# A change to a kernel

A Trainium2 kernel in raw Bass. Each change is traced through the code before it is run; then its result is given, and at the end why.

## The inputs

From the reference program:

~~~python
kernel_name = 'mk_xattn_ffn_d1_seqx_r4_71cc5c'
~~~

The reference program's inputs, by name, type and shape:

~~~text
x: float32 [4, 1024, 256]
ctx_768: float32 [4, 64, 192]
L0_xattn_Wq: float32 [256, 1024]
L0_xattn_Wk: float32 [192, 1024]
L0_xattn_Wv: float32 [192, 1024]
L0_xattn_Wo: float32 [1024, 256]
L0_xattn_bo: float32 [256]
L0_ffn_gate_w: float32 [8, 256]
L0_ffn_gate_b: float32 [8]
L0_ffn_w1: float32 [8, 256, 352]
L0_ffn_b1: float32 [8, 352]
L0_ffn_w3: float32 [8, 256, 352]
L0_ffn_b3: float32 [8, 352]
L0_ffn_w2: float32 [8, 352, 256]
L0_ffn_b2: float32 [8, 256]
L0_ffn_sw1: float32 [256, 352]
L0_ffn_sb1: float32 [352]
L0_ffn_sw3: float32 [256, 352]
L0_ffn_sb3: float32 [352]
L0_ffn_sw2: float32 [352, 256]
L0_ffn_sb2: float32 [256]
~~~

## The kernel

This version passes the check below. Parts that the changes do not touch are left out, as marked.

~~~python
from contextlib import ExitStack
import concourse.bass as bass
from concourse import mybir
F32 = mybir.dt.float32
F32R = mybir.dt.float32r
BF16 = mybir.dt.bfloat16
I32 = mybir.dt.int32
ALU = mybir.AluOpType
ACT = mybir.ActivationFunctionType
AX = mybir.AxisListType
P = 128
BANK = 512
PADS = P
LN_EPS = 1e-5
LOWEST = -3.0e38
def wait(eng, sem, n):
    if not isinstance(n, int) or n > 0:
        eng.wait_ge(sem, n)
def xattn_moe(nc, x, ctx, Wq, Wk, Wv, Wo, bo, gate_w, gate_b, w1, b1, w3, b3, w2, b2,
              sw1, sb1, sw3, sb3, sw2, sb2, out):
    B, N, D = x.shape
    _, NK, DC = ctx.shape
    INNER = Wq.shape[1]
    DH = 64
    HEADS = INNER // DH
    E, _, H = w1.shape
    TOP = 2
    T = B * N
    NT = T // P
    TPB = N // P
    KD = D // P
    HK = HEADS * NK
    NJ = INNER // P
    BK = B * NK
    KC = [(0, P), (P, DC - P)]
    SCALE = DH ** -0.5
# ... lines 37 to 53 stand in the diff
    def tiles_of(rows):
        return rows[0:T, :].rearrange("(b p j) d -> p b j d", p=P, j=TPB)
    x_tiles = tiles_of(x.rearrange("b n d -> (b n) d"))
    out_tiles = tiles_of(out)
    xn2_dram = nc.dram_tensor("xn2_scratch", [T + PADS, D], F32, kind="Internal").ap()
    acc_dram = [nc.dram_tensor(f"acc{i}_scratch", [T + PADS, D], F32, kind="Internal").ap() for i in range(2)]
    slots_dram = nc.dram_tensor("slots_scratch", [BLOCKS * P, 2], I32, kind="Internal").ap()
    xn2_tiles = tiles_of(xn2_dram)
    acc_tiles = [tiles_of(a) for a in acc_dram]
    stack = ExitStack()
    with stack:
        def sb(name, shape, dt, on=stack):
            return on.enter_context(nc.sbuf_tensor(name, shape, dt))
        def sem(name):
            return stack.enter_context(nc.semaphore(name))
# ... lines 69 to 79 left out
        pre = ExitStack()
# ... lines 81 to 89 left out
        yrow = sb("yrow", [P, YRING, D], F32)
        ws13h = sb("ws13h", [P, KD, 2 * H], F32R)
        ws2h = sb("ws2h", [P, KH, D], F32R)
        raw = ExitStack()
# ... lines 94 to 96 left out
        ws13l = sb("ws13l", [P, KD, 2 * H], F32R)
        ws2l = sb("ws2l", [P, KH, D], F32R)
        bs13 = sb("bs13", [P, 2 * H], F32)
        init = ExitStack()
# ... lines 101 to 111 stand in the diff
        wkl = sb("wkl", [P, 2, INNER], F32R, pre)
# ... lines 113 to 124 stand in the diff
        xTl = sb("xTl", [P, 2, D], F32R, att)
        st1 = sb("st1", [P, 2, 6], F32, att)
        mv1 = sb("mv1", [P, 2, 2], F32, att)
        rs1 = sb("rs1", [P, 2, 2], F32, att)
        nm1 = sb("nm1", [P, 2, 1], F32, att)
        pre = ExitStack()
        raw = ExitStack()
# ... lines 132 to 156 left out
        marked = sb("marked", [P, TOP, 8, E], F32, att)
        mark = sb("mark", [P, TOP, 8, E], F32, att)
        score = sb("score", [P, 8, E], F32, att)
        biased = sb("biased", [P, 8, E], F32, att)
        chosen = sb("chosen", [P, 8 + 1, E], BF16, att)
# ... lines 162 to 167 stand in the diff
        math = ExitStack()
        sb("below_math", [P, (E - 2) * KD * 2 * H], F32, math)
        rest_marked = sb("rest_marked", [P, TOP, NREST, E], F32, math)
        rest_mark = sb("rest_mark", [P, TOP, NREST, E], F32, math)
# ... lines 172 to 177 left out
        passed8 = sb("passed8", [P, NU, E], F32, math)
        begin8 = sb("begin8", [P, NU, E], F32, math)
        units = sb("units", [P, 4, NU], F32, math)
        sums8 = sb("sums8", [P, 3, E], F32, math)
# ... lines 182 to 196 stand in the diff
        hid = sb("hid", [P, 2, H3], F32)
        hTh = sb("hTh", [P, H3], F32R)
        hTl = sb("hTl", [P, H3], F32R)
        uv = sb("uv", [P, 2, H], F32)
        logits = sb("logits", [P, NT, E], F32)
        tri = sb("tri", [P, P], BF16)
# ... lines 203 to 209 left out
        ps = stack.enter_context(nc.psum_tensor("ps", [P, 8, BANK], F32))
        def f32(ap):
            return ap.bitcast(F32)
# ... lines 213 to 236 left out
        pad2_zero = sem("pad2_zero")
        const_ok = sem("const_ok")
        table_out = sem("table_out")
        zero_out = sem("zero_out")
# ... lines 241 to 255 left out
        xTl_ok = sem("xTl_ok")
# ... lines 257 to 267 left out
        O_ok = sem("O_ok")
# ... lines 269 to 276 left out
        xn2_out = sems("xn2_out")
# ... lines 278 to 280 left out
        lg_ok = sem("lg_ok")
        rt = sem("rt")
        rt_sub = sem("rt_sub")
        rt_exp = sem("rt_exp")
        chosen_ok = sem("chosen_ok")
        rank_ok = sem("rank_ok")
        slot_ok = sem("slot_ok")
        eid_ok = sem("eid_ok")
        rank_copied = sem("rank_copied")
        empty_raw = sem("empty_raw")
# ... lines 291 to 298 stand in the diff
        gather_in = [sem(f"gather_in{i}") for i in range(RING)]
        X_ok = sem("X_ok")
# ... lines 301 to 305 left out
        h_ok = sem("h_ok")
        H_ok = sem("H_ok")
# ... lines 308 to 317 stand in the diff
        out_ok = sem("out_ok")
        all_out = sem("all_out")
        y_out = sems("y_out")
        NALL = NT + NU
        def steps(n, lead, lag, body, begun=None):
            for s in range(-lead if begun is None else begun, n + lag):
                body(s, s % 2)
# ... lines 325 to 330 left out
        LAG = 4
        def unit_steps(eng, body, begun=0):
            r0 = (R0 + LAG + RING) // RING * RING
            r1 = r0 + (R1 - r0) // RING * RING
            for s in range(begun, r0):
                body(s, s % RING)
            loop(eng, r0, r1, lambda s, m: body(s, m, True), RING)
            for s in range(r1, NALL + LAG):
# ... lines 339 to 346 stand in the diff
            return len([i for i in range(NALL) if not R0 <= i < R1 and i < t and i % RING == t % RING])
        def has(t, n):
            return not isinstance(t, int) or 0 <= t < n
# ... lines 350 to 370 left out
        def _(sp):
            def tile_step(s, par):
                t = s + 3
                if has(t, NT):
                    wait(sp, xn_ok, t - 1)
                    sp.dma_start(xin[:, (par + 1) % 2, :], x_tiles[:, t // TPB, t % TPB, :]).then_inc(x_in[(par + 1) % 2], 16)
                t = s - 5
                if has(t, NT):
                    wait(sp, xn2_ok, t + 1)
                    sp.dma_start(xn2_tiles[:, t // TPB, t % TPB, :], xn2[:, (par + 1) % 2, :]).then_inc(xn2_out[(par + 1) % 2], 16)
                t = s - 4
                if has(t, NT):
                    wait(sp, x2_ok, t + 1)
                    sp.dma_start(acc_tiles[0][:, t // TPB, t % TPB, :], x2[:, par, :]).then_inc(x2_out[par], 16)
                t = s - 2
                if has(t, NT):
                    wait(sp, x2_ok, t - 1)
                    sp.dma_start(xres[:, par, :], x_tiles[:, t // TPB, t % TPB, :]).then_inc(xres_in[par], 16)
# ... lines 389 to 402 left out
            sp.dma_start(bs13[:, 0:H], sb1.rearrange("(a d) -> a d", a=1).to_broadcast([P, H])).then_inc(small_in, 16)
            sp.dma_start(bs13[:, H:2 * H], sb3.rearrange("(a d) -> a d", a=1).to_broadcast([P, H])).then_inc(small_in, 16)
            sp.dma_start(ws13[:, :, 0:H], sw1.rearrange("(k p) h -> p k h", p=P)).then_inc(sw_in, 16)
            sp.dma_start(ws13[:, :, H:2 * H], sw3.rearrange("(k p) h -> p k h", p=P)).then_inc(sw_in, 16)
            sp.wait_ge(raw2_zero, 1)
            sp.dma_start(ws2[:, 0:KH - 1, :], sw2[0:(KH - 1) * P, :].rearrange("(c p) d -> p c d", p=P)).then_inc(sw_in, 16)
            sp.dma_start(ws2[0:HR, KH - 1, :], sw2[(KH - 1) * P:H, :]).then_inc(sw_in, 16)
            sp.dma_start(ws2[HR:HR + 1, KH - 1, :], sb2.rearrange("(a d) -> a d", a=1)).then_inc(sw_in, 16)
# ... lines 411 to 447 stand in the diff
                                 b[e, :].rearrange("(a h) -> a h", a=1).to_broadcast([P, H])).then_inc(b13_in, 16)
            def unit_slots(u):
# ... lines 450 to 472 stand in the diff
            sp.wait_ge(Y_ok, R1)
# ... lines 474 to 480 stand in the diff
                    sp.dma_start(sums[:, i, q, :, :], acc_tiles[i][:, b, j:j + QUAD, :]).then_inc(sums_in[q], 16)
            for q in range(NT // QUAD):
                b, j = divmod(q * QUAD, TPB)
                sp.wait_ge(out_ok, q + 1)
                sp.dma_start(out_tiles[:, b, j:j + QUAD, :], sums[:, 0, q, :, :]).then_inc(all_out, 16)
            sp.wait_ge(all_out, 16 * (NT // QUAD))
        @block.gpsimd
        def _(pool):
# ... lines 489 to 492 left out
            pool.memset(ws2[:, KH - 1, :], 0.0).then_inc(raw2_zero, 1)
# ... lines 494 to 496 left out
            pool.iota(record[:, :, :, 0].rearrange("p (b j) k -> p b j k", j=TPB), pattern=[[N, B], [1, TPB], [0, TOP]], base=0,
                      channel_multiplier=TPB).then_inc(const_ok, 1)
# ... lines 499 to 503 left out
            def tile_step(s, par):
                t = s + 1
                if has(t, NT):
                    p = (par + 1) % 2
                    wait(pool, mv1_ok, t + 1)
                    wait(pool, xn_ok, t - 1)
                    pool.tensor_tensor(rs1[:, p, 0:1], mv1[:, p, 1:2], eps[:, :], ALU.add).then_inc(eps1_ok, 1)
                    wait(pool, eps1_ok, t + 1)
                    pool.tensor_tensor(rs1[:, p, 1:2], rs1[:, p, 0:1], minus_half[:, :], ALU.pow).then_inc(rstd1_ok, 1)
                    wait(pool, rstd1_ok, t + 1)
                    pool.tensor_scalar(nm1[:, p, :], mv1[:, p, 0:1], rs1[:, p, 1:2], -1.0, ALU.mult,
                                       ALU.mult).then_inc(nm1_ok, 1)
                t = s - 5
                if has(t, NT):
                    p = (par + 1) % 2
                    wait(pool, mv2_ok, t + 1)
                    wait(pool, xn2_ok, t - 1)
                    pool.tensor_tensor(rs2[:, p, 0:1], mv2[:, p, 1:2], eps[:, :], ALU.add).then_inc(eps2_ok, 1)
                    wait(pool, eps2_ok, t + 1)
                    pool.tensor_tensor(rs2[:, p, 1:2], rs2[:, p, 0:1], minus_half[:, :], ALU.pow).then_inc(rstd2_ok, 1)
                    wait(pool, rstd2_ok, t + 1)
                    pool.tensor_scalar(nm2[:, p, :], mv2[:, p, 0:1], rs2[:, p, 1:2], -1.0, ALU.mult,
                                       ALU.mult).then_inc(nm2_ok, 1)
                t = s - 2
                if has(t, NT):
                    p = par
                    wait(pool, inv_ok, t + 1)
                    heads = prob[:, p, :].rearrange("p (h k) -> p h k", k=NK)
                    pool.tensor_tensor(heads, heads, hinv[:, p, :].unsqueeze(2).to_broadcast([P, HEADS, NK]),
                                       ALU.mult).then_inc(norm_ok, 1)
# ... lines 534 to 537 left out
            for c, (kind, j) in enumerate(w_plan):
                if (kind, j) == ("V", 1):
                    pool.wait_ge(bo_hi, 1)
                    pool.tensor_tensor(bol[0:1, :], bo_row[0:1, :], f32(boh[0:1, :]), ALU.subtract).then_inc(bo_lo, 1)
# ... lines 542 to 549 left out
            pool.memset(yrow[:, :, :], 0.0).then_inc(zero_ok, 1)
            pool.memset(ones[:, :], 1.0).then_inc(const_ok, 1)
            pool.memset(tri[:, :], 1.0).then_inc(const_ok, 1)
# ... lines 553 to 555 left out
            pool.iota(unit_no[:, :], pattern=[[1, NU]], base=0, channel_multiplier=0, allow_small_or_imprecise_dtypes=True).then_inc(const_ok, 1)
            pool.iota(carry[:, :], pattern=[[T, E]], base=0, channel_multiplier=0, allow_small_or_imprecise_dtypes=True).then_inc(const_ok, 1)
            pool.iota(region[:, :], pattern=[[T, E]], base=0, channel_multiplier=0, allow_small_or_imprecise_dtypes=True).then_inc(const_ok, 1)
            pool.memset(chosen[:, 8, :], 0.0).then_inc(const_ok, 1)
            pool.wait_ge(const_ok, 14)
            pool.affine_select(out=tri[:, :], in_=tri[:, :], compare_op=ALU.is_gt, fill=0.0, base=0,
                               pattern=[[1, P]], channel_multiplier=-1).then_inc(const_ok, 1)
            pool.affine_select(out=upto[:, :, :], in_=upto[:, :, :], compare_op=ALU.is_ge, fill=0.0, base=0,
                               pattern=[[1, E], [-1, E]], channel_multiplier=0).then_inc(const_ok, 1)
            def scatter_record(t, k):
                wait(pool, scat_out[k], 16 * t)
                pool.indirect_dma_start(slots_dram, bass.IndirectOffsetOnAxis(ap=slot[:, k, t:t + 1], axis=0),
                                        record[:, t, k, :], None).then_inc(scat_out[k], 16)
            def begin_step(s, par):
                tile_step(s, par)
                for g, (a, b) in enumerate(GROUPS):
                    t = a + s - (b + 6 + STAGES)
                    if a <= t < b:
# ... lines 574 to 579 stand in the diff
                if s == 4:
                    pool.tensor_tensor(ws13l[:, 1, :], ws13[:, 1, :], f32(ws13h[:, 1, :]), ALU.subtract).then_inc(sw_lo, 1)
                if s == 5:
                    pool.wait_ge(sw_hi, 2)
                    pool.tensor_tensor(ws2l[:, :, :], ws2[:, :, :], f32(ws2h[:, :, :]), ALU.subtract).then_inc(sw_lo, 1)
            pool.wait_ge(table_out, 16)
            steps(NT, 1, 5, begin_step, begun=1)
            for half in xn2_out + x2_out:
# ... lines 588 to 597 stand in the diff
                    scatter_record(t, k)
            def gather(u):
                m = (R0 + u) % RING
                pool.wait_ge(slots_in[u % RING], 16 * (u // RING) + 16)
                pool.wait_ge(X_ok, R0 + u - RING + 1)
                pool.indirect_dma_start(xrow[:, m, :], None, xn2_dram,
                                        bass.IndirectOffsetOnAxis(ap=slots[:, u, 0:1], axis=0)).then_inc(gather_in[m], 16)
            def scatter_add(u):
# ... lines 606 to 608 left out
                pool.indirect_dma_start(acc_dram[u % 2], bass.IndirectOffsetOnAxis(ap=slots[:, u, 0:1], axis=0),
                                        yrow[:, m % YRING, :], None, compute_op=ALU.add).then_inc(y_out[u % 2], 16)
            ahead = RING - 2
# ... lines 612 to 618 stand in the diff
                    gather(u + ahead)
        @block.scalar
        def _(act):
            def tile_step(s, par):
                t = s - 6
                if has(t, NT):
# ... lines 625 to 627 left out
                    act.activation(xn2T[:, p, :], ps[:, 0, 0:D], ACT.Copy).then_inc(xn2T_ok, 1)
                t = s - 5
                if has(t, NT):
# ... lines 631 to 633 left out
                    wait(act, xn2_out[p], before(t))
# ... lines 635 to 672 left out
            def high(kind, j):
                if j < NJ:
                    for sem_in, n in {"K": ((wk_in, 32),), "V": ((wv_in, 32),), "O": ((wo_in, 16),)}[kind]:
                        act.wait_ge(sem_in, n)
                    for out_, in_ in zip(w_pieces(kind, j, "high"), w_pieces(kind, j, "raw")):
                        last = act.activation(out_, in_, ACT.Copy)
                    last.then_inc(pre_w_hi, 1)
            for c, (kind, j, i) in enumerate(plan):
                bank = ps[:, c % 8, :]
# ... lines 682 to 705 left out
                elif kind == "V":
                    if j == 0:
# ... lines 708 to 710 left out
                        act.activation(boh[0:1, :], bo_row[0:1, :], ACT.Copy).then_inc(bo_hi, 1)
# ... lines 712 to 719 left out
                else:
                    leave(c, Uh[:, 2 * i:2 * i + 2, j, :], bank.rearrange("p (b d) -> p b d", b=2)).then_inc(pre_act, 1)
# ... lines 722 to 724 left out
            def zero_rows(rows):
                act.dma_start(rows, yrow[:, 0:rows.shape[1], :]).then_inc(zero_out, 16)
            def begin_step(s, par):
# ... lines 728 to 757 stand in the diff
                    if is_routed(t, routed):
# ... lines 759 to 770 stand in the diff
                if has(t, NALL):
                    p = m % 2
                    wait(act, X_ok, t + 1)
                    wait(act, UV_ok, t - 1)
                    act.activation(uxTh[:, p, :], ps[:, 0, 0:D], ACT.Copy).then_inc(uxTh_ok, 1)
                t = s - 3
                if has(t, NALL):
                    wait(act, H_ok, t + 1)
                    wait(act, Y_ok, t)
                    act.activation(hTh[:, :], ps[:, 5, 0:H3], ACT.Copy).then_inc(hTh_ok, 1)
                t = s - 2
                if has(t, NALL):
# ... lines 783 to 792 stand in the diff
            def heads(ap):
                return ap.rearrange("p (h k) -> p h k", k=NK)
            linked = [0]
            def link(ins):
                linked[0] += 1
                ins.then_inc(rt, 1)
                dve.wait_ge(rt, linked[0])
            def route(stage, g, a, b, marked, mark, score, biased, chosen, v, rank):
                n = b - a
                def over_e(ap):
                    return ap.unsqueeze(2).to_broadcast([P, n, E])
                def over_t(ap):
                    return ap.unsqueeze(1).to_broadcast([P, n, E])
                def best(k):
                    link(dve.tensor_reduce(v[:, 3, :], biased, AX.X, ALU.max))
                    link(dve.tensor_tensor(marked[:, 0, :, :], biased, over_e(v[:, 3, :]), ALU.is_ge))
                    link(dve.tensor_tensor(marked[:, 0, :, :], marked[:, 0, :, :], over_t(pref[:, :]), ALU.mult))
                    link(dve.tensor_reduce(v[:, 3, :], marked[:, 0, :, :], AX.X, ALU.max))
                    link(dve.tensor_tensor(mark[:, k, :, :], marked[:, 0, :, :], over_e(v[:, 3, :]), ALU.is_equal))
                if stage == 0:
                    link(dve.tensor_reduce(v[:, 0, :], logits[:, a:b, :], AX.X, ALU.max))
                    dve.tensor_tensor(marked[:, 0, :, :], logits[:, a:b, :], over_e(v[:, 0, :]), ALU.subtract).then_inc(rt_sub, 1)
                elif stage == 1:
                    dve.wait_ge(rt_exp, g + 1)
                    link(dve.tensor_reduce(v[:, 1, :], score, AX.X, ALU.add))
                    link(dve.reciprocal(v[:, 2, :], v[:, 1, :]))
                    link(dve.tensor_tensor(score, score, over_e(v[:, 2, :]), ALU.mult))
                    link(dve.tensor_tensor(biased, score, over_t(gateb_bc[:, :]), ALU.add))
                elif stage == 2:
                    best(0)
                elif stage == 3:
                    link(dve.scalar_tensor_tensor(out=biased, in0=mark[:, 0, :, :], scalar=LOWEST, in1=biased,
                                                  op0=ALU.mult, op1=ALU.add))
                    best(1)
                elif stage == 4:
                    dve.tensor_tensor(chosen[:, 0:n, :], mark[:, 0, :, :], mark[:, 1, :, :], ALU.add).then_inc(chosen_ok, 1)
                    link(dve.tensor_tensor(marked, mark, score.unsqueeze(1).to_broadcast([P, TOP, n, E]), ALU.mult))
                    link(dve.tensor_reduce(record[:, a:b, :, 1].rearrange("p t k -> p k t").bitcast(F32), marked, AX.X, ALU.add))
                else:
                    link(dve.tensor_tensor(biased, rank[:, 0:n, :], over_t(carry[:, :]), ALU.add))
                    link(dve.tensor_tensor(carry[:, :], rank[:, n, :], carry[:, :], ALU.add))
                    link(dve.tensor_tensor(marked, mark, biased.unsqueeze(1).to_broadcast([P, TOP, n, E]), ALU.mult))
                    link(dve.tensor_reduce(v[:, 4:6, :], marked, AX.X, ALU.add))
                    dve.tensor_copy(slot[:, :, a:b], v[:, 4:6, :]).then_inc(slot_ok, 1)
            def tile_step(s, par):
# ... lines 838 to 858 left out
                if has(t, NT):
# ... lines 860 to 867 left out
                    dve.tensor_tensor(heads(prob[:, p, 0:HS * NK]), scores[:, 0:HS, :],
                                      hmax[:, p, 0:HS].unsqueeze(2).to_broadcast([P, HS, NK]),
                                      ALU.subtract).then_inc(sub_ok, 1)
                t = s
                if has(t, NT):
# ... lines 873 to 875 left out
                    dve.tensor_tensor(xTl[:, p, :], ps[:, 0, 0:D], f32(xTh[:, p, :]), ALU.subtract).then_inc(xTl_ok, 1)
                t = s - 3
                if has(t, NT):
                    p = (par + 1) % 2
                    for h in range(2):
                        cols = slice(h * BANK, (h + 1) * BANK)
                        wait(dve, pTh_ok, 2 * t + h + 1)
                        dve.tensor_tensor(pTl[:, p, cols], ps[:, 3 + h, :], f32(pTh[:, p, cols]),
                                          ALU.subtract).then_inc(pTl_ok, 1)
# ... lines 885 to 891 stand in the diff
                    wait(dve, O_ok, t + 1)
                    wait(dve, xres_in[p], before(t) + 16)
                    wait(dve, x2_out[p], before(t))
                    wait(dve, xn2_ok, t - 1)
                    dve.tensor_tensor(x2[:, p, :], ps[:, 5, 0:D], xres[:, p, :], ALU.add).then_inc(x2_ok, 1)
# ... lines 897 to 902 left out
            dve.tensor_scalar(empty[:, :, 0], empty[:, :, 0], P - 1, T, ALU.bitwise_and, ALU.bitwise_or).then_inc(empty_ok, 1)
# ... lines 904 to 912 left out
            for c, (kind, j, i) in enumerate(plan):
                bank = ps[:, c % 8, :]
# ... lines 915 to 941 left out
            def begin_step(s, par):
                tile_step(s, par)
                for g, (a, b) in enumerate(GROUPS):
                    stage = s - (b + 6)
                    if stage == 0 and g == 0:
                        dve.wait_ge(const_ok, 16)
# ... lines 948 to 964 stand in the diff
                    wait(dve, uxTh_ok, t + 1)
                    wait(dve, UV_ok, t - 1)
                    dve.tensor_tensor(uxTl[:, p, :], ps[:, 0, 0:D], f32(uxTh[:, p, :]), ALU.subtract).then_inc(uxTl_ok, 1)
                t = s - 3
                if has(t, NALL):
                    wait(dve, hTh_ok, t + 1)
                    wait(dve, Y_ok, t)
                    dve.tensor_tensor(hTl[:, :], ps[:, 5, 0:H3], f32(hTh[:, :]), ALU.subtract).then_inc(hTl_ok, 1)
                t = s - 1
                if has(t, NALL):
# ... lines 975 to 983 left out
                    wait(dve, z_ok, t)
                    dve.tensor_tensor(uv[:, :, :], ps[:, 1 + 2 * p:3 + 2 * p, 0:H], bias, ALU.add).then_inc(bias_ok, 1)
# ... lines 986 to 993 stand in the diff
                    dve.wait_ge(sums_in[q], 32)
                    if q < NA // QUAD:
                        dve.tensor_tensor(both[0], both[0], both[1], ALU.add).then_inc(out_ok, 1)
                    else:
                        z0 = (q - NA // QUAD) * QUAD
                        dve.tensor_tensor(both[0], both[0], both[1], ALU.add).then_inc(sums_ok, 1)
                        dve.wait_ge(sums_ok, q - NA // QUAD + 1)
# ... lines 1001 to 1013 stand in the diff
            def rest(stage):
                route(stage, len(GROUPS), REST[0], REST[1], rest_marked[:, :, :, :], rest_mark[:, :, :, :], rest_score[:, :, :],
                      rest_biased[:, :, :], rest_chosen[:, :, :], rest_v[:, :, :],
                      ps[:, 7, 0:(NREST + 1) * E].rearrange("p (t e) -> p t e", e=E))
# ... lines 1018 to 1020 left out
            dve.wait_ge(rank_ok, len(GROUPS) + 1)
# ... lines 1022 to 1025 left out
            passed, begun, local, block_no = (units[:, i, :] for i in range(4))
# ... lines 1027 to 1048 left out
        def _(pe):
# ... lines 1050 to 1058 left out
            for c, (kind, j, i) in enumerate(plan):
                cols = slice(j * P, (j + 1) * P)
                bank = ps[:, c % 8, :]
# ... lines 1062 to 1082 left out
                else:
                    pe.wait_ge(pre_w_lo, w_number["O", j] + 1)
                    pe.wait_ge(pre_dve, number["V", j, 0] + 1)
                    for b in range(2):
# ... lines 1087 to 1089 left out
                        if j == 0:
                            pe.wait_ge(bo_lo, 1)
                            pe.matmul(bank[:, b * D:(b + 1) * D], head0[0:1, :], boh[0:1, :], start=False, stop=False)
                            last = pe.matmul(bank[:, b * D:(b + 1) * D], head0[0:1, :], bol[0:1, :], start=False, stop=True)
                last.then_inc(pre_pe, 1)
            pe.wait_ge(pre_act, NPRE)
# ... lines 1096 to 1102 stand in the diff
                                     chosen[:, t:t + 1, :].to_broadcast([P, n - t, E]), start=False, stop=(t == n - 1),
                                     skip_group_check=True)
                return last
            def tile_step(s, par):
# ... lines 1107 to 1113 left out
                if has(t, NT):
                    wait(pe, xTl_ok, t + 1)
# ... lines 1116 to 1126 left out
                if has(t, NT):
                    scores(t, (par + 1) % 2, 1).then_inc(S_ok, 1)
                t = s
                if has(t, NT):
                    p = par
                    wait(pe, xn_ok, t + 1)
                    wait(pe, xTl_ok, t)
                    wait(pe, lg_ok, t - 5)
# ... lines 1135 to 1138 left out
                if has(t, NT):
                    p = (par + 1) % 2
                    wait(pe, norm_ok, t + 1)
                    for h in range(2):
                        wait(pe, pTl_ok, 2 * t + h - 1)
                        for i in range(NJ // 2):
                            j = h * (NJ // 2) + i
                            last = pe.transpose(ps[:, 3 + h, i * P:(i + 1) * P], prob[:, p, j * P:(j + 1) * P], ident[:, :])
                        last.then_inc(PT_ok, 1)
                for g, (a, b) in enumerate(GROUPS):
                    if s == b + 6 + STAGES - 1:
                        pe.wait_ge(chosen_ok, g + 1)
                        pe.wait_ge(xTl_ok, s + 1)
                        ranks(0, chosen, b - a).then_inc(rank_ok, 1)
                t = s - 4
                if has(t, NT):
                    p = par
                    b = t // TPB
                    wait(pe, pTl_ok, 2 * t + 2)
                    wait(pe, x2_ok, t)
                    product(ps[:, 5, 0:D],
                            lambda k, part: (pTh, pTl)[part][:, p, k * P:(k + 1) * P],
                            lambda k, part: (Uh, Ul)[part][:, bass.ds(b, 1), k, :].rearrange("p a d -> p (a d)"),
                            NJ).then_inc(O_ok, 1)
                t = s - 5
                if has(t, NT):
                    p = (par + 1) % 2
                    wait(pe, xn2_ok, t + 1)
                    wait(pe, lg_ok, t)
                    wait(pe, xTl_ok, s + 1 if has(s, NT) else NT)
                    for g, (a, b) in enumerate(GROUPS):
                        if s == b + 6 + STAGES - 1:
                            pe.wait_ge(rank_copied, g + 1)
# ... lines 1172 to 1175 left out
            def unit_step(s, m, routed=None):
# ... lines 1177 to 1179 left out
                    return parts[part][:, bass.ds(e, 1), k, cols].rearrange("p a n -> p (a n)")
                e_uv = e_y = None
# ... lines 1182 to 1188 stand in the diff
                    if e_uv is None:
                        both = pe.value_load(step_experts[0:1, bass.ds(s - R0, 1)], min_val=0, max_val=E * E - 1)
                    e_y = both // E
                t = s - 4
                if has(t, NALL):
                    p = m % 2
                    wait(pe, hTl_ok, t + 1)
# ... lines 1196 to 1202 stand in the diff
                    product(ps[:, 6 + p, 0:D],
                            lambda k, part: (hTh, hTl)[part][:, k * P:(k + 1) * P],
                            lambda k, part: weights(w2s, e_y, k, part, slice(0, D)), KH).then_inc(Y_ok, 1)
                t = s
                if has(t, NALL):
                    if is_routed(t, routed):
                        wait(pe, gather_in[m], 16 * ((t - R0) // RING) + 16)
# ... lines 1210 to 1260 left out
~~~

## The check

Each version is built for the chip and then run in the instruction-level simulator with its race detector on. The run must end, and the outputs must be finite and agree with the reference within bounds. A version can fail by a data race, a semaphore race, a deadlock, NaN or inf, wrong values, a read of memory that it has not written, or a refusal by the build. The simulator fills memory that was never written with NaN and refuses most reads of bytes that still belong to an earlier tile. The race detector takes semaphore waits and drains, with what follows from them, as order. Queue order serves between TensorE's matmuls and transposes, except in the row-tile case below; on another engine it does not order a compute instruction's write after an earlier compute instruction's read, whatever the distance. It also counts as data races, when nothing orders them, two engines on one PSUM bank and 32-partition quadrant, reads included; two matmuls from different row tiles of one tiling mode into one bank and quadrant; and two Pool instructions in which different Q7 cores both read or both write the same 16 partitions, the cores being counted from each operand's start partition. A wait on an engine's compute instruction covers its earlier compute instructions. Most reads of SBUF or PSUM bytes last written under another tensor's name are refused, padding included.

## Change 1, to the kernel above

~~~diff
--- before.py
+++ after.py
@@ -37,17 +37,18 @@
     HS = 8
     H3 = 3 * P
     KH = H3 // P
+    EARLY13, EARLY2 = 5, 6
     HR = H - (KH - 1) * P
     NU = TOP * NT + E - 1
     RING = 8
     YRING = 4
     QUAD = 4
-    NA = 20
+    NA = 16
     NB = NT - NA
     R0, R1 = NA, NA + NU
-    GROUPS = ((0, 8), (8, 16))
-    REST = (16, NT)
-    NREST = NT - 16
+    GROUPS = ((0, 8), (8, 16), (16, 22))
+    REST = (22, NT)
+    NREST = NT - 22
     STAGES = 6
     BLOCKS = E * NT + E
     assert HK == 2 * BANK and BK == 2 * P and D == 2 * P and NK == 64 and HR < P
@@ -101,11 +102,11 @@
         empty = sb("empty", [P, BLOCKS, 2], I32, init)
         init.close()
         att = ExitStack()
-        Ah = sb("Ah", [P, B, KD, HK], F32R, att)
-        Al = sb("Al", [P, B, KD, HK], F32R, att)
         pre = ExitStack()
+        sb("A_of_batch0", [P, 2 * KD * HK], F32, pre)
         wq_sb = sb("wq_sb", [P, KD, INNER], F32, pre)
         wkh = sb("wkh", [P, 2, INNER], F32R, pre)
+        sb("A_of_batch1", [P, 2 * KD * HK], F32, pre)
         raw = ExitStack()
         wk_raw = sb("wk_raw", [P, 2, INNER], F32, raw)
         raw.close()
@@ -113,12 +114,14 @@
         wqTh = sb("wqTh", [P, 2, D], F32R, pre)
         wqTl = sb("wqTl", [P, 2, D], F32R, pre)
         kTh = sb("kTh", [P, 2, 2, BK], F32R, pre)
+        sb("A_of_batch2", [P, 2 * KD * HK], F32, pre)
         kTl = sb("kTl", [P, 2, 2, BK], F32R, pre)
         ctx_sb = sb("ctx_sb", [P, 2, DC], F32, pre)
         zeros = sb("zeros", [P, 2 * 2 * BK], F32, pre)
         pre.close()
-        Uh = sb("Uh", [P, B, NJ, D], F32R, att)
-        Ul = sb("Ul", [P, B, NJ, D], F32R, att)
+        AU = sb("AU", [P, B, 4, KD * HK], F32R, att)
+        Ah, Al = (AU[:, :, i, :].rearrange("p b (k n) -> p b k n", k=KD) for i in (0, 1))
+        Uh, Ul = (AU[:, :, i, :].rearrange("p b (j d) -> p b j d", j=NJ) for i in (2, 3))
         xin = sb("xin", [P, 2, D], F32, att)
         xn = sb("xn", [P, 2, D], F32, att)
         xTh = sb("xTh", [P, 2, D], F32R, att)
@@ -162,6 +165,15 @@
         rank = sb("rank", [P, 8 + 1, E], F32, att)
         gv = sb("gv", [P, 6, 8], F32, att)
         att.close()
+        raw = ExitStack()
+        w13_raw = sb("w13_raw", [P, E, KD, 2 * H], F32, raw)
+        w2_raw = sb("w2_raw", [P, E, KH, D], F32, raw)
+        raw.close()
+        tail = ExitStack()
+        zrow = sb("zrow", [P, NB, D], F32, tail)
+        tail.close()
+        w13l = sb("w13l", [P, E, KD, 2 * H], F32R)
+        w2l = sb("w2l", [P, E, KH, D], F32R)
         tail = ExitStack()
         sums = sb("sums", [P, 2, NT // QUAD, QUAD, D], F32, tail)
         tail.close()
@@ -182,15 +194,6 @@
         math.close()
         w13h = sb("w13h", [P, E, KD, 2 * H], F32R)
         w2h = sb("w2h", [P, E, KH, D], F32R)
-        raw = ExitStack()
-        w2_raw = sb("w2_raw", [P, E, KH, D], F32, raw)
-        w13_raw = sb("w13_raw", [P, E, KD, 2 * H], F32, raw)
-        raw.close()
-        w2l = sb("w2l", [P, E, KH, D], F32R)
-        tail = ExitStack()
-        zrow = sb("zrow", [P, NB, D], F32, tail)
-        tail.close()
-        w13l = sb("w13l", [P, E, KD, 2 * H], F32R)
         b13 = sb("b13", [P, E, 2 * H], F32)
         uxTh = sb("uxTh", [P, 2, D], F32R)
         uxTl = sb("uxTl", [P, 2, D], F32R)
@@ -291,8 +294,10 @@
         empty_ok = sem("empty_ok")
         scat_out = [sem(f"scat_out{k}") for k in range(TOP)]
         slots_in = [sem(f"slots_in{i}") for i in range(RING)]
-        raw_in = [sem(f"raw_in{e}") for e in range(E)]
-        w_hi = sem("w_hi")
+        raw13_in = [sem(f"raw13_in{e}") for e in range(E)]
+        raw2_in = [sem(f"raw2_in{e}") for e in range(E)]
+        w13_hi = sem("w13_hi")
+        w2_hi = sem("w2_hi")
         w_lo = sem("w_lo")
         b13_in = sem("b13_in")
         xrow_in = [sem(f"xrow_in{i}") for i in range(RING)]
@@ -308,10 +313,9 @@
         hTh_ok = sem("hTh_ok")
         hTl_ok = sem("hTl_ok")
         Y_ok = sem("Y_ok")
-        x2_in = [sem(f"x2_in{i}") for i in range(YRING)]
-        sum_row_ok = sem("sum_row_ok")
+        shared_row_ok = sem("shared_row_ok")
         y_ok = sem("y_ok")
-        sum_row_out = [sem(f"sum_row_out{i}") for i in range(YRING)]
+        shared_row_out = [sem(f"shared_row_out{i}") for i in range(YRING)]
         z_row_ok = sem("z_row_ok")
         sums_in = [sem(f"sums_in{q}") for q in range(NT // QUAD)]
         sums_ok = sem("sums_ok")
@@ -339,8 +343,6 @@
                 body(s, s % RING)
         def is_routed(t, routed):
             return R0 <= t < R1 if isinstance(t, int) else routed
-        def is_shared(t, routed):
-            return has(t, NALL) and not is_routed(t, routed)
         def shared_tile(t):
             return t if t < R0 else t - NU
         def loads_before(t):
@@ -411,37 +413,40 @@
             tile_step(-1, 1)
             sp.wait_ge(pre_pe, NPRE)
             sp.wait_ge(pre_dve, NPRE)
-            steps(NT, 3, 5, tile_step, begun=0)
+            def load_w13(e):
+                sp.wait_ge(O_ok, TPB if e < EARLY13 else 2 * TPB)
+                sp.dma_start(w13_raw[:, e, :, 0:H], w1[e, :, :].rearrange("(k p) h -> p k h", p=P)).then_inc(raw13_in[e], 16)
+                sp.dma_start(w13_raw[:, e, :, H:2 * H], w3[e, :, :].rearrange("(k p) h -> p k h", p=P)).then_inc(raw13_in[e], 16)
+            def load_w2(e):
+                sp.wait_ge(pad2_zero, 1 if e < EARLY2 else 2)
+                sp.dma_start(w2_raw[:, e, 0:KH - 1, :], w2[e, 0:(KH - 1) * P, :].rearrange("(c p) d -> p c d", p=P)).then_inc(raw2_in[e], 16)
+                sp.dma_start(w2_raw[0:HR, e, KH - 1, :], w2[e, (KH - 1) * P:H, :]).then_inc(raw2_in[e], 16)
+                sp.dma_start(w2_raw[HR:HR + 1, e, KH - 1, :], b2[e, :].rearrange("(a d) -> a d", a=1)).then_inc(raw2_in[e], 16)
+            def begin_step(s, par):
+                tile_step(s, par)
+                if s in (13, 14, 15, 16, 17):
+                    load_w13(s - 13)
+                if s in (21, 22, 23):
+                    load_w13(s - 16)
+                if 24 <= s < 24 + EARLY2:
+                    load_w2(s - 24)
+                if s in (31, 32):
+                    load_w2(s - 25)
+                if s == 20:
+                    for half in xn2_out:
+                        sp.wait_ge(half, 16 * RING // 2)
+                    for t in range(RING):
+                        shared_x(t)
             def shared_x(t):
                 m, i = t % RING, shared_tile(t)
                 wait(sp, X_ok, t - RING + 1)
                 sp.dma_start(xrow[:, m, :], xn2_tiles[:, i // TPB, i % TPB, :]).then_inc(xrow_in[m], 16)
-            def shared_x2(t):
-                m = t % YRING
-                wait(sp, sum_row_out[m], 16 * (t // YRING))
-                sp.dma_start(yrow[:, m, :], acc_tiles[0][:, t // TPB, t % TPB, :]).then_inc(x2_in[m], 16)
-            def shared_sum(t):
-                m = t % YRING
-                sp.wait_ge(sum_row_ok, t + 1)
-                sp.dma_start(acc_tiles[0][:, t // TPB, t % TPB, :], yrow[:, m, :]).then_inc(sum_row_out[m], 16)
+            steps(NT, 3, 5, begin_step, begun=0)
             for half in xn2_out + x2_out:
                 sp.wait_ge(half, before(NT))
-            sp.wait_ge(zero_out, 176)
-            for t in range(RING):
-                shared_x(t)
-                if t < YRING:
-                    shared_x2(t)
             sp.wait_ge(O_ok, NT)
             sp.wait_ge(lg_ok, NT)
             sp.wait_ge(x2_ok, NT)
-            for e in range(E):
-                sp.dma_start(w13_raw[:, e, :, 0:H], w1[e, :, :].rearrange("(k p) h -> p k h", p=P)).then_inc(raw_in[e], 16)
-                sp.dma_start(w13_raw[:, e, :, H:2 * H], w3[e, :, :].rearrange("(k p) h -> p k h", p=P)).then_inc(raw_in[e], 16)
-                sp.dma_start(w2_raw[:, e, 0:KH - 1, :], w2[e, 0:(KH - 1) * P, :].rearrange("(c p) d -> p c d", p=P)).then_inc(raw_in[e], 16)
-                if e == 0:
-                    sp.wait_ge(pad2_zero, 1)
-                sp.dma_start(w2_raw[0:HR, e, KH - 1, :], w2[e, (KH - 1) * P:H, :]).then_inc(raw_in[e], 16)
-                sp.dma_start(w2_raw[HR:HR + 1, e, KH - 1, :], b2[e, :].rearrange("(a d) -> a d", a=1)).then_inc(raw_in[e], 16)
             for e in range(E):
                 for i, b in enumerate((b1, b3)):
                     sp.dma_start(b13[:, e, i * H:(i + 1) * H],
@@ -450,23 +455,12 @@
                 wait(sp, slots_in[u % RING], 16 * (u // RING))
                 row = sp.value_load(unit_row[0:1, u:u + 1], min_val=0, max_val=(BLOCKS - 1) * P)
                 sp.dma_start(slots[:, u, :], slots_dram[bass.ds(row, P), :]).then_inc(slots_in[u % RING], 16)
-            for s in range(4, NA + LAG + 1):
-                if s == NA - 4:
-                    sp.wait_ge(eid_ok, 1)
-                    for half in scat_out:
-                        sp.wait_ge(half, 16 * NT)
-                    for u in range(RING):
-                        unit_slots(u)
-                t = s + 4
-                if RING <= t < NA:
-                    shared_x(t)
-                t = s - 5
-                if 0 <= t < NA:
-                    shared_sum(t)
-                t = s - 2
-                if YRING <= t < NA:
-                    shared_x2(t)
-            for u in range(RING, NU):
+            for t in range(RING, NA):
+                shared_x(t)
+            sp.wait_ge(eid_ok, 1)
+            for half in scat_out:
+                sp.wait_ge(half, 16 * NT)
+            for u in range(NU):
                 unit_slots(u)
             for t in range(R1, NALL):
                 shared_x(t)
@@ -474,7 +468,7 @@
             sp.wait_ge(y_out[0], 16 * len(range(0, NU, 2)))
             sp.wait_ge(y_out[1], 16 * len(range(1, NU, 2)))
             for m in range(YRING):
-                sp.wait_ge(sum_row_out[m], 16 * len(range(m, NA, YRING)))
+                sp.wait_ge(shared_row_out[m], 16 * len(range(m, NA, YRING)))
             for q in range(NT // QUAD):
                 b, j = divmod(q * QUAD, TPB)
                 for i in range(2):
@@ -574,6 +568,12 @@
                         pool.wait_ge(slot_ok, g + 1)
                         for k in range(TOP):
                             scatter_record(t, k)
+                if s == 22:
+                    pool.wait_ge(O_ok, 2 * TPB)
+                    pool.memset(w2_raw[:, 0:EARLY2, KH - 1, :], 0.0).then_inc(pad2_zero, 1)
+                if s == 30:
+                    pool.wait_ge(O_ok, 3 * TPB)
+                    pool.memset(w2_raw[:, EARLY2:E, KH - 1, :], 0.0).then_inc(pad2_zero, 1)
                 if s == 3:
                     pool.wait_ge(sw_hi, 1)
                     pool.tensor_tensor(ws13l[:, 0, :], ws13[:, 0, :], f32(ws13h[:, 0, :]), ALU.subtract)
@@ -588,10 +588,14 @@
                 pool.wait_ge(half, before(NT))
             pool.wait_ge(O_ok, NT)
             pool.wait_ge(lg_ok, NT)
-            pool.memset(w2_raw[:, :, KH - 1, :], 0.0).then_inc(pad2_zero, 1)
             pool.memset(hid[:, :, H:H3], 0.0).then_inc(hid_one, 1)
             pool.wait_ge(hid_one, 1)
             pool.memset(hid[:, :, H:H + 1], 1.0).then_inc(hid_one, 1)
+            for g, (a, b) in enumerate(GROUPS):
+                pool.wait_ge(slot_ok, g + 1)
+                for t in range(max(a, a + NT + 5 - (b + 6 + STAGES)), b):
+                    for k in range(TOP):
+                        scatter_record(t, k)
             pool.wait_ge(slot_ok, len(GROUPS) + 1)
             for t in range(*REST):
                 for k in range(TOP):
@@ -612,7 +616,7 @@
             for u in range(ahead):
                 gather(u)
             for m in range(YRING):
-                pool.wait_ge(sum_row_out[m], 16 * len(range(m, NA, YRING)))
+                pool.wait_ge(shared_row_out[m], 16 * len(range(m, NA, YRING)))
             for u in range(NU):
                 scatter_add(u)
                 if u + ahead < NU:
@@ -728,30 +732,43 @@
                 for g, (a, b) in enumerate(GROUPS):
                     if s == b + 6 + 1:
                         act.wait_ge(rt_sub, g + 1)
-                        act.activation(score[:, :, :], marked[:, 0, :, :], ACT.Exp).then_inc(rt_exp, 1)
+                        act.activation(score[:, 0:b - a, :], marked[:, 0, 0:b - a, :], ACT.Exp).then_inc(rt_exp, 1)
                 tile_step(s, par)
+                if 31 <= s < 31 + EARLY13:
+                    high13(s - 31)
                 if s == 1:
                     act.wait_ge(sw_in, 80)
                     act.activation(ws13h[:, :, :], ws13[:, :, :], ACT.Copy).then_inc(sw_hi, 1)
                 if s == 2:
                     act.activation(ws2h[:, :, :], ws2[:, :, :], ACT.Copy).then_inc(sw_hi, 1)
-                if s < 9:
-                    zero_rows(acc_dram[1].rearrange("(p n) d -> p n d", p=P)[:, 4 * s:min(4 * s + 4, NT + 1), :])
-                if s in (9, 10):
-                    zero_rows((acc_dram[0], xn2_dram)[s - 9][T:T + PADS, :].unsqueeze(1))
+                if s < NB // QUAD:
+                    b, j = divmod(NA + s * QUAD, TPB)
+                    zero_rows(acc_tiles[1][:, b, j:j + QUAD, :])
+                if 8 <= s < 11:
+                    zero_rows((acc_dram[0], xn2_dram, acc_dram[1])[s - 8][T:T + PADS, :].unsqueeze(1))
+            def high13(e):
+                act.wait_ge(raw13_in[e], 32)
+                if e < EARLY13:
+                    act.wait_ge(O_ok, 3 * TPB)
+                if e == E - 2:
+                    act.wait_ge(eid_ok, 1)
+                for k in range(KD):
+                    act.activation(w13h[:, e, k, :], w13_raw[:, e, k, :], ACT.Copy).then_inc(w13_hi, 1)
+            def high2(e):
+                act.wait_ge(raw2_in[e], 48)
+                flat = [a[:, e, :, :].rearrange("p c d -> p (c d)") for a in (w2h, w2_raw)]
+                act.activation(flat[0], flat[1], ACT.Copy).then_inc(w2_hi, 1)
             act.wait_ge(zero_ok, 1)
             steps(NT, 1, 6, begin_step, begun=0)
             act.wait_ge(rt_sub, len(GROUPS) + 1)
             act.activation(rest_score[:, :, :], rest_marked[:, 0, :, :], ACT.Exp).then_inc(rt_exp, 1)
-            def high(e):
-                act.wait_ge(raw_in[e], 80)
-                if e == E - 2:
-                    act.wait_ge(eid_ok, 1)
-                for k in range(KD):
-                    act.activation(w13h[:, e, k, :], w13_raw[:, e, k, :], ACT.Copy).then_inc(w_hi, 1)
-                flat = [a[:, e, :, :].rearrange("p c d -> p (c d)") for a in (w2h, w2_raw)]
-                act.activation(flat[0], flat[1], ACT.Copy).then_inc(w_hi, 1)
+            def shared_z(t):
+                act.wait_ge(shared_row_ok, t + 1)
+                act.dma_start(acc_tiles[1][:, t // TPB, t % TPB, :], yrow[:, t % YRING, :]).then_inc(shared_row_out[t % YRING], 16)
             def unit_step(s, m, routed=None):
+                t = s - 5
+                if isinstance(t, int) and 0 <= t < NA:
+                    shared_z(t)
                 t = s - 4
                 if has(t, NALL):
                     y = m % YRING
@@ -759,12 +776,16 @@
                         u = t - R0
                         wait(act, Y_ok, t + 1)
                         if isinstance(u, int) and u < YRING:
-                            act.wait_ge(sum_row_out[y], 16 * len(range(y, NA, YRING)))
+                            act.wait_ge(shared_row_out[y], 16 * len(range(y, NA, YRING)))
                         else:
                             wait(act, y_out[m % 2], 16 * ((s - R0 - 6) // 2))
                         act.activation(yrow[:, y, :], ps[:, 6 + m % 2, 0:D], ACT.Copy,
                                        scale=slots[:, bass.ds(u, 1), 1].bitcast(F32)).then_inc(y_ok, 1)
-                    elif t >= R1:
+                    elif t < R0:
+                        wait(act, Y_ok, t + 1)
+                        wait(act, shared_row_out[y], 16 * (t // YRING))
+                        act.activation(yrow[:, y, :], ps[:, 6 + m % 2, 0:D], ACT.Copy).then_inc(shared_row_ok, 1)
+                    else:
                         wait(act, Y_ok, t + 1)
                         act.activation(zrow[:, t - R1, :], ps[:, 6 + m % 2, 0:D], ACT.Copy).then_inc(z_row_ok, 1)
                 t = s
@@ -783,10 +804,14 @@
                     p = m % 2
                     wait(act, z_ok, t + 1)
                     act.activation(hid[:, p, 0:H], hid[:, p, 0:H], ACT.Silu).then_inc(h_ok, 1)
-                if isinstance(s, int) and 2 <= s < 2 + E:
-                    high(s - 2)
+                if isinstance(s, int) and 1 <= s < 1 + E // 2:
+                    high2(2 * s - 2)
+                    high2(2 * s - 1)
+                if isinstance(s, int) and 5 <= s < 5 + E - EARLY13:
+                    high13(s - 5 + EARLY13)
             act.wait_ge(lg_ok, NT)
             act.wait_ge(hid_one, 2)
+            act.wait_ge(zero_out, 16 * (NB // QUAD + 3))
             unit_steps(act, unit_step)
         @block.vector
         def _(dve):
@@ -885,7 +910,7 @@
                 for g, (a, b) in enumerate(GROUPS):
                     if s == b + 6 + STAGES - 1:
                         dve.wait_ge(rank_ok, g + 1)
-                        dve.tensor_copy(rank[:, :, :].rearrange("p t e -> p (t e)"), ps[:, 0, 0:(b - a + 1) * E]).then_inc(rank_copied, 1)
+                        dve.tensor_copy(rank[:, 0:b - a + 1, :].rearrange("p t e -> p (t e)"), ps[:, 0, 0:(b - a + 1) * E]).then_inc(rank_copied, 1)
                 t = s - 4
                 if has(t, NT):
                     p = par
@@ -948,17 +973,25 @@
                     if stage == STAGES - 1:
                         dve.wait_ge(rank_copied, g + 1)
                     if 0 <= stage < STAGES:
-                        route(stage, g, a, b, marked[:, :, :, :], mark[:, :, :, :], score[:, :, :], biased[:, :, :],
-                              chosen[:, :, :], gv[:, :, :], rank[:, :, :])
+                        n = b - a
+                        if stage == 0 and n < 8:
+                            link(dve.memset(chosen[:, n, :], 0.0))
+                        route(stage, g, a, b, marked[:, :, 0:n, :], mark[:, :, 0:n, :], score[:, 0:n, :], biased[:, 0:n, :],
+                              chosen[:, :, :], gv[:, :, 0:n], rank[:, :, :])
+                if 33 <= s < 33 + EARLY13:
+                    low13(s - 33)
+            def low13(e):
+                for k in range(KD):
+                    wait(dve, w13_hi, KD * e + k + 1)
+                    last = dve.tensor_tensor(w13l[:, e, k, :], w13_raw[:, e, k, :], f32(w13h[:, e, k, :]), ALU.subtract)
+                last.then_inc(w_lo, 1)
+            def low2(e):
+                wait(dve, w2_hi, e + 1)
+                flat = [a[:, e, :, :].rearrange("p c d -> p (c d)") for a in (w2l, w2_raw, w2h)]
+                dve.tensor_tensor(flat[0], flat[1], f32(flat[2]), ALU.subtract).then_inc(w_lo, 1)
             dve.wait_ge(small_in, 80)
             steps(NT, 2, 6, begin_step, begun=0)
             def unit_step(s, m, routed=None):
-                t = s - 4
-                if is_shared(t, routed) and t < R0:
-                    p, y = m % 2, m % YRING
-                    wait(dve, Y_ok, t + 1)
-                    wait(dve, x2_in[y], 16 * (t // YRING) + 16)
-                    dve.tensor_tensor(yrow[:, y, :], ps[:, 6 + p, 0:D], yrow[:, y, :], ALU.add).then_inc(sum_row_ok, 1)
                 t = s
                 if has(t, NALL):
                     p = m % 2
@@ -986,8 +1019,10 @@
                     wait(dve, bias_ok, t + 1)
                     wait(dve, H_ok, t - 1)
                     dve.tensor_tensor(hid[:, p, 0:H], uv[:, 0, :], uv[:, 1, :], ALU.mult).then_inc(z_ok, 1)
-                if isinstance(s, int) and 5 <= s < 5 + 2 * E and s % 2:
-                    low(s // 2 - 2)
+                if isinstance(s, int) and 4 <= s < 4 + E:
+                    low2(s - 4)
+                if isinstance(s, int) and 4 + E <= s < 4 + E + E - EARLY13:
+                    low13(s - 4 - E + EARLY13)
                 q = s - NALL - LAG + NT // QUAD if isinstance(s, int) else -1
                 if q >= 0:
                     both = [sums[:, i, q, :, :].rearrange("p a d -> p (a d)") for i in range(2)]
@@ -1001,13 +1036,6 @@
                         dve.wait_ge(z_row_ok, z0 + QUAD)
                         dve.tensor_tensor(both[0], both[0], zrow[:, z0:z0 + QUAD, :].rearrange("p a d -> p (a d)"),
                                           ALU.add).then_inc(out_ok, 1)
-            def low(e):
-                for k in range(KD):
-                    wait(dve, w_hi, 3 * e + k + 1)
-                    dve.tensor_tensor(w13l[:, e, k, :], w13_raw[:, e, k, :], f32(w13h[:, e, k, :]), ALU.subtract)
-                wait(dve, w_hi, 3 * e + 3)
-                flat = [a[:, e, :, :].rearrange("p c d -> p (c d)") for a in (w2l, w2_raw, w2h)]
-                dve.tensor_tensor(flat[0], flat[1], f32(flat[2]), ALU.subtract).then_inc(w_lo, 1)
             dve.wait_ge(lg_ok, NT)
             dve.wait_ge(O_ok, NT)
             link(dve.memset(rest_chosen[:, NREST, :], 0.0))
@@ -1096,7 +1124,7 @@
             pe.wait_ge(pre_dve, NPRE)
             pe.wait_ge(small_in, 80)
             def ranks(bank, chosen, n):
-                pe.matmul(ps[:, bank, 0:(n + 1) * E], tri[:, :], chosen[:, :, :].rearrange("p t e -> p (t e)"), start=True, stop=False,
+                pe.matmul(ps[:, bank, 0:(n + 1) * E], tri[:, :], chosen[:, 0:n + 1, :].rearrange("p t e -> p (t e)"), start=True, stop=False,
                           skip_group_check=True)
                 for t in range(n):
                     last = pe.matmul(ps[:, bank, (t + 1) * E:(n + 1) * E], ones[:, :],
@@ -1182,7 +1210,7 @@
                 if is_routed(s - 1, routed):
                     if isinstance(s, int) and s - 1 == R0:
                         pe.wait_ge(eid_ok, 1)
-                        pe.wait_ge(w_lo, E)
+                        pe.wait_ge(w_lo, 2 * E)
                     both = pe.value_load(step_experts[0:1, bass.ds(s - R0, 1)], min_val=0, max_val=E * E - 1)
                     e_uv = both % E
                 if is_routed(s - 4, routed):
@@ -1196,7 +1224,7 @@
                     if is_routed(t - 2, routed):
                         wait(pe, y_ok, t - 1 - R0)
                     elif t < R0 + 2:
-                        wait(pe, sum_row_ok, t - 1)
+                        wait(pe, shared_row_ok, t - 1)
                     else:
                         wait(pe, z_row_ok, t - 1 - R1)
                     w2s = (w2h, w2l) if is_routed(t, routed) else (ws2h, ws2l)
~~~

### Trace

1. Hunks in diff order.
- Constants: EARLY13, EARLY2 = 5, 6; NA 20→16; a third group (16, 22); REST = (22, NT).
- SBUF: the A and U tensors become AU, ordered by batch. w13_raw, w2_raw, zrow, w13l and w2l move to the start of the att area, and w13h and w2h move behind them.
- Semaphores: raw_in and w_hi are split into 13 and 2 halves; x2_in goes; sum_row becomes shared_row.
- SP: weight loads and the first shared_x calls move into the attention steps; shared_x2 and shared_sum go.
- Pool: the pad memset is split between s=22 and s=30; leftover scatters are added after the steps.
- Act: early high13, less zeroing, shared_z; high2 and the late high13 run in the unit steps.
- DVE: the rank copy is cut to n+1 rows and route's views of marked, mark, score, biased and gv to n, chosen row n is zeroed, low13 and low2 are added, the shared sum goes.
- PE: ranks reads n+1 rows; w_lo is awaited at 2E; shared_row_ok replaces sum_row_ok.

2. Sizes. BK = 256 with NK = 64 gives B = 4. HK = 1024 gives INNER = 1024, NJ = 8, D = 256, KD = 2. The removed zeroing ran s<9 with `min(4 * s + 4, NT + 1)`, so NT+1 lies in 33..36. NT is a multiple of QUAD, so NT = 32 and TPB = 8. The load steps 13–17 and 21–23 cover experts 0..7, so E = 8 and NU = 71.

3. Overlay of w13_raw on AU. One batch of AU is 4·2·1024·4 = 32768 B. One expert of w13_raw is 16H B, with H below 384, so five experts take at most 30640 B and stay in batch 0. `sp.wait_ge(O_ok, TPB if e < EARLY13 else 2 * TPB)` therefore waits for the last product of batch 0. PE runs scores for a tile before its product, and O_ok sits on a later matmul, so the Ah reads are covered too. The exact end of w2_raw depends on H; with H = 352 experts 0..5 end at 63488 B, inside batch 1, and the memset at s=22 waits for `O_ok, 2 * TPB`. Nothing wrong is visible.

4. Early w13h. With H = 352 it starts at 69632 B and five experts end at 97792 B, in batch 2 (65536..98304). `act.wait_ge(O_ok, 3 * TPB)` guards it. In the loops, PE has tile 23's product at s=27 and Act asks at s=31, so no cycle arises here. w13l lies exactly on w13_raw with the same layout, so low13 works in place after w13_hi.

5. SP at s=20 waits `half, 16 * RING // 2` = 64 on each xn2_out. Could a later tile's partial increments meet it? Act waits `xn2_out[p], before(t)` before it rewrites xn2, so the stores of one half run one at a time. Value 64 then means four whole stores. Where xrow lies is in lines left out, so its early filling stays open.

6. Third group on PE, the rank step. The lines are `if s == b + 6 + STAGES - 1:`, `pe.wait_ge(chosen_ok, g + 1)`, `pe.wait_ge(xTl_ok, s + 1)`, then `ranks(0, chosen, b - a)`.
- Group 0, b=8: s = 19, xTl_ok ≥ 20.
- Group 1, b=16: s = 27, xTl_ok ≥ 28.
- Group 2, b=22: s = 22+6+6−1 = 33, xTl_ok ≥ 34.
Who increments xTl_ok? The DVE line in tile_step, `...ALU.subtract).then_inc(xTl_ok, 1)`, under `t = s` and `if has(t, NT)`, once per tile. Its highest value is 32. The neighbouring wait at t = s−5 is written `s + 1 if has(s, NT) else NT`, but this one is a plain wait_ge without that cap. PE must run s=33, since lg for tile 31 is at s = 37. The wait for 34 can never be met: PE stops there.

7. What hangs on it. rank_ok never reaches 3, so DVE at s=33 stops at `dve.wait_ge(rank_ok, g + 1)` with g=2. slot_ok never reaches 3. O_ok stops short of 32 too, since at s=33 PE has not yet issued tile 29's product (t = s−4, placed after the groups loop). SP's `sp.wait_ge(O_ok, NT)` therefore stays unmet. No engine can release PE.

8. Third group on Pool, independently. `t = a + s - (b + 6 + STAGES)` gives t = s−20 for groups 0 and 1, and t = 16 + s − 34 = s−18 for group 2. At s=34 group 1 issues t=14 and group 2 asks for t=16. `wait(pool, scat_out[k], 16 * t)` needs 256, while only records 0..14 have been issued, at most 240. Pool alone issues these scatters and record 15 comes at s=35, so this too would block for ever. It lies behind the PE stop, because `pool.wait_ge(slot_ok, g + 1)` already fails with 3.

9. The leftover scatters after the steps: a + NT + 5 − 34 = 19 for group 2, so tiles 19..21, matching s=34..36 having done 16..18; group 1 gives range(17, 16), empty. The coverage of tiles is right; only the order in step 8 is wrong.

10. Shared rows. Act writes yrow at t<R0 after `shared_row_out[y], 16 * (t // YRING)`, and shared_z for t−1 runs a step later, so row reuse after four tiles is awaited. acc_tiles[1] rows 16..31 are zeroed by four DMAs, rows 0..15 are written by shared_z, and zero_out is awaited at 16·(4+3) = 112. The count agrees: four in s<4 and three at s=8..10.

11. w_lo: eight increments from low13 and eight from low2, 16 = 2E. low13 at s=33..37 and at unit steps 12..14; low2 at 4..11. The counts agree.

12. Weighing. The PE wait for xTl_ok ≥ 34 against a maximum of 32 holds on every schedule, and the scatter order on Pool would block as well. A race from the unseen place of xrow is only possible and has no printed support. The forecast is that the run stalls at step 33 of the attention loop and ends as a deadlock.

Verdict before the run: it deadlocks (chance of passing: 2 in 100).

### Result

The version deadlocked.

~~~text
DeadlockException: Deadlock detected!
simulate(): machine quiescent with 20 timeline(s) still parked — deadlock:
  The program has branches, so an instruction said to be still to come may never run.
  Core 0: PE is stuck at I-10297 (Matmult, kernel.py:1127): xTl_ok (Sem141) is 32 and must be >= 34. Everything found on this core that adds to it has run; DVE I-6572 (TensorTensor, kernel.py:901) is the last in program order.
  Core 0: DVE is stuck at I-6644 (TensorCopy, kernel.py:913): rank_ok (Sem173) is 2 and must be >= 3. PE I-10303 (Matmult, kernel.py:1130) would add 1, but comes 6 ins
~~~

## Trying a fix

Step 6 found this fault: PE stands at the third group's rank matmul, where xTl_ok is 32 and must be >= 34; rank_ok stops at 2, as step 7 says. Step 8's Pool order, hidden behind it, needs repair too. The message is cut after "comes 6 ins".

~~~diff
--- before.py
+++ after.py
@@ -564,5 +564,5 @@
                 tile_step(s, par)
                 for g, (a, b) in enumerate(GROUPS):
-                    t = a + s - (b + 6 + STAGES)
+                    t = s - (8 + 6 + STAGES)
                     if a <= t < b:
                         pool.wait_ge(slot_ok, g + 1)
@@ -594,5 +594,5 @@
             for g, (a, b) in enumerate(GROUPS):
                 pool.wait_ge(slot_ok, g + 1)
-                for t in range(max(a, a + NT + 5 - (b + 6 + STAGES)), b):
+                for t in range(max(a, NT + 5 - (8 + 6 + STAGES)), b):
                     for k in range(TOP):
                         scatter_record(t, k)
@@ -1177,5 +1177,6 @@
                     if s == b + 6 + STAGES - 1:
                         pe.wait_ge(chosen_ok, g + 1)
-                        pe.wait_ge(xTl_ok, s + 1)
+                        pe.wait_ge(xTl_ok, min(s + 1, NT))
+                        pe.wait_ge(lg_ok, s - 5)
                         ranks(0, chosen, b - a).then_inc(rank_ok, 1)
                 t = s - 4
~~~

The cap makes the wait reachable. Past tile 31 no x transpose waits for bank 0, so lg_ok >= 28 likely covers the read of tile 27's logits; earlier steps already wait for it. Pool issues tile s - 20 throughout: 16 at step 36, then 17 to 21, then the rest. The main risks are a misread logits order in the left-out lines and an overlay race, such as early xrow, that the stop hid. Chance of passing: 77 in 100.

The patched version passed the check.

The pass confirms the three hunks together; the patched version was not run on a chip. The cap cures the stall, and the Pool hunks cure the hidden one. That bank 0 needs `lg_ok` at step 33 rests on left-out lines and was not tested alone. The third group's scatters start at step 36, not 34, so tiles 17 and 18 lose their place in the loop. The literal 8 in both Pool lines still ties them to the present `GROUPS`.

## Why change 1 failed

The rule comes from the code: a wait indexed by the step may ask for no more than its semaphore's final count, and `xTl_ok` rises once per tile under `has(t, NT)`. The same uncapped line stands in the passing kernel. There the last group ended at 16, so the largest demand was 28 at s = 27.

The scatters have a rule too: `16 * t` counts all earlier tiles, so one queue must issue them in tile order. Before the change both groups held eight tiles and shared the offset of 20 steps.

A chip would be harmed too: the page "Debugging Trainium Hangs" of the Trainium skill lists unsatisfiable semaphore waits as a cause of hangs.

The trace in hindsight. Step 6 decided it, with the right line, step and both values. Step 7's `rank_ok` consequence matches the DVE line of the message.

Step 8's second deadlock recounts correctly, though no run showed it; the patched version issues the scatters in tile order.

Step 5 left xrow's place open; the patched version passed the check, which found no race there.

To carry over. When a new group or stage pushes a step-indexed wait past the tile count, compare the largest value asked for with the semaphore's final count. Check also that overlapping groups still issue in the order their waits count.
